# A change to a kernel

A Trainium2 kernel in raw Bass. Each change is traced through the code before it is run; then its result is given, and at the end why.

## The inputs

From the reference program:

~~~python
kernel_name = 'mk_xattn_ffn_d4_seqx_r4_557b29'
~~~

The reference program's inputs, by name, type and shape:

~~~text
x: float32 [4, 512, 256]
ctx_1024: float32 [4, 512, 256]
mask_BxSxS2_ff0: float32 [4, 512, 512]
L0_xattn_Wq: float32 [256, 256]
L0_xattn_Wk: float32 [256, 256]
L0_xattn_Wv: float32 [256, 256]
L0_xattn_Wo: float32 [256, 256]
L0_ffn_attention_mask: float32 [4, 1, 1024, 1024]
L0_ffn_position_ids: int32 [4, 1024]
L0_ffn_router_w: float32 [256, 1]
L0_ffn_router_b: float32 [1]
L0_ffn_wq: float32 [256, 256]
L0_ffn_wk: float32 [256, 256]
L0_ffn_wv: float32 [256, 256]
L0_ffn_wo: float32 [256, 256]
L0_ffn_w1: float32 [256, 1024]
L0_ffn_w2: float32 [1024, 256]
L0_ffn_ln1: float32 [256]
L0_ffn_ln2: float32 [256]
L1_ffn_clip_x: float32 [1]
L1_ffn_clip_down: float32 [1]
L1_ffn_w_gate: float32 [704, 256]
L1_ffn_w_up: float32 [704, 256]
L1_ffn_w_down: float32 [256, 704]
L2_xattn_Wq: float32 [256, 256]
L2_xattn_bq: float32 [256]
L2_xattn_Wk: float32 [256, 256]
L2_xattn_bk: float32 [256]
L2_xattn_Wv: float32 [256, 256]
L2_xattn_bv: float32 [256]
L2_xattn_Wo: float32 [256, 256]
L2_xattn_bo: float32 [256]
L2_ffn_w_router: float32 [8, 256]
L2_ffn_w1_stack: float32 [8, 256, 256]
L2_ffn_w2_stack: float32 [8, 256, 256]
L2_ffn_ws1: float32 [512, 256]
L2_ffn_ws2: float32 [256, 512]
L3_xattn_ln_g: float32 [256]
L3_xattn_ln_b: float32 [256]
L3_xattn_cln_g: float32 [256]
L3_xattn_cln_b: float32 [256]
L3_xattn_Wq: float32 [256, 1024]
L3_xattn_Wkv: float32 [256, 128]
L3_xattn_Wout: float32 [1024, 256]
L3_xattn_W1: float32 [256, 2048]
L3_xattn_W2: float32 [1024, 256]
L3_ffn_gate_w: float32 [8, 256]
L3_ffn_w1: float32 [8, 256, 704]
L3_ffn_w2: float32 [8, 704, 256]
L3_ffn_w3: float32 [8, 256, 704]
~~~

## The kernel

This version passes the check below. Parts that the changes do not touch are left out, as marked.

~~~python
from contextlib import ExitStack
import concourse.bass as bass
from concourse import mybir
ALU = mybir.AluOpType
ACT = mybir.ActivationFunctionType
AX = mybir.AxisListType.X
F32 = mybir.dt.float32
F16 = mybir.dt.float16
BF16 = mybir.dt.bfloat16
I32 = mybir.dt.int32
P = 128
B = 4
S = 512
D = 256
TT = S // P
DC = D // P
NEG = -3.0e38
ROUND = 12582912.0
# ... lines 19 to 32 stand in the diff
    def __init__(self, eng, sem, base=0):
        self.eng, self.sem, self.base, self.n = eng, sem, base, 0
    def __call__(self, ins):
        self.n += 1
        ins.then_inc(self.sem, 1)
        self.eng.wait_ge(self.sem, self.base + self.n)
# ... lines 39 to 41 left out
        self.sem, self.names, self.next = sem, names, 0
# ... lines 43 to 46 left out
    def wait(self, eng, name, it=0):
# ... lines 48 to 50 left out
    def __init__(self, st, tag="", eps=1e-5):
        self.st, self.nc, self.core, self.eps = st, st.nc, st.core, eps
# ... lines 53 to 83 left out
        self.nc, self.dram = nc, dram
# ... lines 85 to 87 left out
        self.ps = ctx.enter_context(nc.psum_tensor("ps", [P, 8, S], F32))
def load_stage(core):
    nc = core.nc
    with Stage(core, "load") as st:
# ... lines 92 to 98 left out
        def _(pool):
# ... lines 100 to 102 left out
            nc.gpsimd.affine_select(out=core.ident[:], in_=core.ident[:], compare_op=ALU.not_equal, fill=1.0,
                                    base=0, pattern=[[-1, P]], channel_multiplier=1).then_inc(made, 1)
# ... lines 105 to 112 left out
def transpose_tokens(nc, core, src, bank, c, inc):
    for j in range(TT):
        last = nc.tensor.transpose(core.ps[:, bank, j * P:(j + 1) * P], src[:, j, c * P:(c + 1) * P], core.ident[:])
    last.then_inc(inc, 1)
def sigmoid_attention_stage(core):
    nc, dram = core.nc, core.dram
# ... lines 119 to 138 stand in the diff
        @block.sync
        def _(sp):
# ... lines 141 to 146 stand in the diff
        @block.gpsimd
        def _(pool):
            with pool.Fori(0, B) as b:
                norm.pool(pool, b)
        @block.tensor
# ... lines 152 to 158 stand in the diff
                def claim():
                    n = ring[0]
# ... lines 161 to 166 stand in the diff
                        last = nc.tensor.matmul(core.ps[:, bank, :], w[:, c, g * P:(g + 1) * P], rhs[:, c, :],
                                                start=(c == 0), stop=(c == DC - 1))
                    last.then_inc(ring_full, 1)
                pe.wait_ge(ctx_in, b * 16 + 16)
                for g in range(HG):
                    project(wk, g, ctxT)
                for j in range(TT):
                    bank = claim()
                    for c in range(DC):
                        last = nc.tensor.matmul(core.ps[:, bank, :], ctxT[:, c, j * P:(j + 1) * P], wv[:, c, :],
                                                start=(c == 0), stop=(c == DC - 1))
                    last.then_inc(ring_full, 1)
# ... lines 179 to 212 stand in the diff
                        last = nc.tensor.matmul(core.ps[:, bank, 0:D], oT[:, g, j * P:(j + 1) * P], wo[:, g, :],
# ... lines 214 to 250 stand in the diff
    HALF = 64
    T2 = 2
    H, HD = 16, 16
    HG, STRIP = 4, 32
    F = 1024
    FT = F // P
    NA = D + 2
    with Stage(core, "l0f") as st:
# ... lines 259 to 267 left out
        base = st.sb("slot_base", [B, 1])
# ... lines 269 to 289 left out
        qT, kT = (st.sb(n, [P, HG, T2 * P]) for n in ("qT", "kT"))
        prob = st.sb("prob", [P, H, P])
# ... lines 292 to 294 left out
        oT = st.sb("oT", [P, DC, T2 * P])
# ... lines 296 to 298 left out
        small_in, weights_in, mask_in = st.sem("small_in"), st.sem("weights_in"), st.sem("mask_in")
# ... lines 300 to 315 left out
        def _(sp):
            sp.dma_start(rw[:], dram["l0f_rw"].to_broadcast([P, D])).then_inc(small_in, 16)
            sp.dma_start(rb[:], dram["l0f_rb"].to_broadcast([P, 1])).then_inc(small_in, 16)
            sp.dma_start(freq[:], dram["rope_freq"].to_broadcast([P, HD // 2])).then_inc(small_in, 16)
            sp.dma_start(pos[:], dram["pos"]).then_inc(small_in, 16)
            sp.dma_start(base[:], dram["slot_base"]).then_inc(small_in, 16)
            sp.dma_start(ln1[:], dram["l0f_ln1"]).then_inc(small_in, 16)
            sp.dma_start(ln2[:], dram["l0f_ln2"]).then_inc(small_in, 16)
            for dst, name in ((wq, "l0f_wq"), (wk, "l0f_wk"), (wv, "l0f_wv"), (wo, "l0f_wo"), (w1, "l0f_w1"), (w2, "l0f_w2")):
                sp.dma_start(dst[:], dram[name].rearrange("(c p) n -> p c n", p=P)).then_inc(weights_in, 16)
# ... lines 326 to 351 left out
        def _(pe):
            ident = core.ident
            ps = core.ps
            pe.sem_inc(mask_used, 1)
# ... lines 356 to 375 left out
            with pe.Fori(0, B) as b:
# ... lines 377 to 384 left out
                pe.sem_inc(mask_used, 1)
# ... lines 386 to 399 left out
            pe.wait_ge(weights_in, 16 * 6)
# ... lines 401 to 417 left out
            for t in range(T2):
                ve_s.wait(pe, "kT")
                if t:
                    ve_s.wait(pe, "o0")
                for r in range(4):
                    for g in range(HG):
                        last = nc.tensor.matmul(ps[:, 2 + r, g * P:(g + 1) * P],
                                                qT[r * STRIP:(r + 1) * STRIP, g, t * P:(t + 1) * P],
                                                kT[r * STRIP:(r + 1) * STRIP, g, t * P:(t + 1) * P], start=True, stop=True,
                                                tile_position=(r * STRIP, 0))
                pe_s.done(last, f"scores{t}")
                ve_s.wait(pe, f"probs{t}")
# ... lines 430 to 441 left out
            ve_s.wait(pe, "oT")
# ... lines 443 to 470 left out
        def _(dve):
            ps = core.ps
            V = nc.vector
            dve.sem_inc(half_free, 1)
# ... lines 475 to 565 left out
            for bank, dst, name in ((3, q, "q"), (4, k, "k")):
                pe_s.wait(dve, name)
                for t in range(T2):
                    src = ps[:, bank, t * D:(t + 1) * D].rearrange("p (h d) -> p h d", h=H)
# ... lines 570 to 609 left out
            pe_s.wait(dve, "oT")
            ve_s.done(V.tensor_copy(oT[:], ps[:, 7, :].rearrange("p (c s) -> p c s", c=DC)), "oT")
# ... lines 612 to 627 left out
def causal_attention_stage(core):
    nc, dram = core.nc, core.dram
    SCALE = D ** -0.5
    with Stage(core, "l1x") as st:
        norm = Norm(st)
        xn = st.sb("xn", [P, TT, D])
        xnT = st.sb("xnT", [P, DC, S])
        ctx = st.sb("ctx", [P, 2, TT, D])
        ctxT = st.sb("ctxT", [P, 2, DC, S])
        future = st.sb("future", [P, P])
        prob = st.sb("prob", [P, TT, S])
# ... lines 639 to 650 left out
        def _(sp):
            with sp.Fori(0, B // 2) as pair:
                for i in range(2):
                    sp.wait_ge(row_used, pair * 2 + i + 1)
                    sp.dma_start(ctx[:, i, :, :], dram["ctx"][pair * 2 + i].rearrange("(j p) d -> p j d", p=P)).then_inc(ctx_in[i], 16)
                    sp.dma_start(ctxT[:, i, :, :], dram["ctxT"][pair * 2 + i].rearrange("(c p) s -> p c s", p=P)).then_inc(ctx_in[i], 16)
        @block.gpsimd
        def _(pool):
            nc.gpsimd.memset(future[:], 0.0).then_inc(zeroed, 1)
            pool.wait_ge(zeroed, 1)
            nc.gpsimd.affine_select(out=future[:], in_=future[:], compare_op=ALU.is_ge, fill=NEG,
                                    base=0, pattern=[[-1, P]], channel_multiplier=1).then_inc(future_made, 1)
# ... lines 663 to 665 left out
        def _(pe):
            ps = core.ps
            pe.sem_inc(row_used, 2)
            with pe.Fori(0, B // 2) as pair:
                for i in range(2):
# ... lines 671 to 699 left out
                    pe.sem_inc(row_used, 1)
# ... lines 701 to 709 left out
        def _(dve):
            ps, V = core.ps, nc.vector
            dve.wait_ge(future_made, 1)
            with dve.Fori(0, B) as b:
# ... lines 714 to 716 left out
                for q in range(TT):
                    pe_s.wait(dve, f"scores{q}", b)
                    own = ps[:, q, q * P:(q + 1) * P]
# ... lines 720 to 734 left out
def quantised_ffn_stage(core):
    nc, dram = core.nc, core.dram
    F = 704
    FT = -(-F // P)
    rows = [min(P, F - f * P) for f in range(FT)]
    QMAX = 127.0
    SLOTS = 3
    with Stage(core, "l1f") as st:
# ... lines 743 to 765 left out
        own, whole, scale, inv = (st.sb(n, [P, 2]) for n in ("own", "whole", "scale", "inv"))
        part = st.sb("part", [P, TT, D])
        small_in, weights_in = st.sem("small_in"), st.sem("weights_in")
# ... lines 769 to 782 left out
        def _(sp):
            for n in ("gate", "up"):
                sp.dma_start(wraw[n][:, 0:FT - 1, :], dram[f"l1f_{n}"][0:(FT - 1) * P, :].rearrange("(f p) d -> p f d", p=P)
                             ).then_inc(weights_in, 16)
                sp.dma_start(wraw[n][0:rows[-1], FT - 1, :], dram[f"l1f_{n}"][(FT - 1) * P:F, :]).then_inc(weights_in, 16)
# ... lines 788 to 801 left out
        def _(act):
            act.wait_ge(small_in, 32)
            nc.scalar.activation(ratio[:], clip[:], ACT.Sigmoid).then_inc(act_ratio, 1)
            with act.Fori(0, B) as b:
                for f, m in enumerate(rows):
                    act.wait_ge(both_full, b * FT + f + 1)
                    act.wait_ge(hidden_ready, b * FT + max(f + 1, SLOTS))
                    nc.scalar.activation(silu[0:m, f % SLOTS, :], core.ps[0:m, 2 * (f % SLOTS), :], ACT.Silu,
                                         scale=gate_scale[0:m, f:f + 1]).then_inc(silu_ready, 1)
# ... lines 811 to 855 left out
        def _(dve):
# ... lines 857 to 880 left out
            for n in ("gate", "up", "down"):
                tiles = [(c, P) for c in range(DC)] if n == "down" else list(enumerate(rows))
                for f, m in tiles:
# ... lines 884 to 887 left out
                    if n != "down":
                        dst = gate_scale if n == "gate" else up_scale
# ... lines 890 to 907 left out
            with dve.Fori(0, B) as b:
# ... lines 909 to 917 left out
                dve.wait_ge(hidden_ready, (b + 1) * FT + SLOTS)
# ... lines 919 to 923 left out
            with dve.Fori(0, B) as b:
                chain = Chain(dve, ve_h, b * 2)
                levels(chain, hq[:], hT[:, :, bass.ds(b * S, S)], inv[:, 1:2], hr[:]).then_inc(hq_ready, 1)
                for j in range(TT):
                    dve.wait_ge(down_full, b * TT + j + 1)
                    V.tensor_tensor(part[:, j, :], ps[:, 6 + j % 2, 0:D], out_row[:], ALU.mult).then_inc(rows_out, 1)
# ... lines 930 to 934 left out
def autocorrelation_stage(core):
    nc, dram = core.nc, core.dram
    BEST = 12
    with Stage(core, "l2x") as st:
        norm = Norm(st)
        xn = st.sb("xn", [P, TT, D])
        xnT = st.sb("xnT", [P, DC, S])
# ... lines 942 to 955 left out
        part = st.sb("part", [P, TT, D])
        rows = dram["delay_rows"]
        weights_in, bias_in, ctx_in, ctx_used = (st.sem(n) for n in ("weights_in", "bias_in", "ctx_in", "ctx_used"))
# ... lines 959 to 973 left out
        def _(sp):
            for dst, name in ((wq, "l2x_Wq"), (wk, "l2x_Wk"), (wv, "l2x_Wv"), (wo, "l2x_Wo"),
                              (basis, "dft_basis"), (inverse, "dft_inverse")):
                sp.dma_start(dst[:], dram[name].rearrange("(c p) n -> p c n", p=P)).then_inc(weights_in, 16)
            for dst, name in ((bq, "l2x_bq"), (bk, "l2x_bk"), (bv, "l2x_bv"), (bo, "l2x_bo")):
                sp.dma_start(dst[:], dram[name].to_broadcast([P, D])).then_inc(bias_in, 16)
            with sp.Fori(0, B) as b:
                sp.wait_ge(ctx_used, b + 1)
                sp.dma_start(ctxT[:], dram["ctxT"][b].rearrange("(c p) s -> p c s", p=P)).then_inc(ctx_in, 16)
            ve_m.wait(sp, "gain")
            for i in range(2):
                sp.dma_start(rows[:, i * S:(i + 1) * S], gain[:]).then_inc(rows_out, 16)
            sp.wait_ge(rows_out, 32)
            for b in range(B):
                for j in range(TT):
                    src = bass.AP(tensor=rows.tensor, offset=b * 2 * S + S - j * P - (P - 1), ap=[[1, P], [1, S]])
                    sp.dma_start(circulant[:, b, j, :], src).then_inc(circulant_in, 16)
            with sp.Fori(0, B) as b:
                sp.wait_ge(ctx_used, b + 1 + B)
# ... lines 993 to 1006 left out
        def _(pe):
            ps = core.ps
            pe.sem_inc(ctx_used, 1)
            pe.wait_ge(weights_in, 16 * 6)
            with pe.Fori(0, B) as b:
# ... lines 1012 to 1028 left out
                pe.sem_inc(ctx_used, 1)
# ... lines 1030 to 1040 left out
            with pe.Fori(0, B) as b:
# ... lines 1042 to 1050 left out
                pe.sem_inc(ctx_used, 1)
# ... lines 1052 to 1064 left out
        def _(dve):
# ... lines 1066 to 1096 left out
            with dve.Fori(0, B) as b:
# ... lines 1098 to 1108 left out
                V.tensor_tensor(rows_now, rows_now, part[:], ALU.add).then_inc(summed, 1)
                dve.wait_ge(summed, b + 1)
class Router:
    def __init__(self, st, name):
        self.st, self.nc, self.core, self.w_name = st, st.nc, st.core, name
        self.norm = Norm(st)
        self.xn = st.sb("xn", [P, TT, D])
        self.xnT = st.sb("xnT", [P, DC, S])
# ... lines 1117 to 1119 left out
        self.probs = st.sb("probs", [P, B * TT, 16])
# ... lines 1121 to 1135 left out
        nc, ps = self.nc, self.core.ps
# ... lines 1137 to 1150 left out
    def scalar(self, act):
        nc = self.nc
        with act.Fori(0, B) as b:
            self.ve.wait(act, "xT", b)
            nc.scalar.activation(self.xT[:, b, :, :], self.xnT[:], ACT.Copy).then_inc(self.kept, 1)
        act.wait_ge(self.centred, 1)
        nc.scalar.activation(self.logits[:], self.logits[:], ACT.Exp).then_inc(self.exp_done, 1)
    def vector(self, dve):
        V, ps = self.nc.vector, self.core.ps
# ... lines 1160 to 1170 left out
        shape = [P, B * TT, 8]
# ... lines 1172 to 1189 left out
def relu_experts_stage(core):
    nc, dram = core.nc, core.dram
    E, FT = 10, 2
    ROUND_E = 2
    UNITS = ROUND_E * B
    with Stage(core, "l2f") as st:
# ... lines 1196 to 1201 left out
        weights_in = [st.sem(f"weights_in{i}") for i in range(ROUND_E)]
# ... lines 1203 to 1207 left out
        def _(sp):
            router.sync(sp)
            with sp.Fori(0, E // ROUND_E) as r:
                for i in range(ROUND_E):
                    sp.wait_ge(weights_used[i], r + 1)
                    sp.dma_start(w1[:, i, :, :], dram["l2f_w1"][r * ROUND_E + i].rearrange("(c p) f -> p c f", p=P)
                                 ).then_inc(weights_in[i], 16)
                    sp.dma_start(w2[:, i, :, :], dram["l2f_w2"][r * ROUND_E + i].rearrange("(c p) f -> p c f", p=P)
                                 ).then_inc(weights_in[i], 16)
# ... lines 1217 to 1220 left out
        def _(pe):
            ps = core.ps
            for i in range(ROUND_E):
                pe.sem_inc(weights_used[i], 1)
            router.tensor(pe)
            with pe.Fori(0, E // ROUND_E) as r:
                def up(u):
                    i, b = divmod(u, B)
                    if b == 0:
                        pe.wait_ge(weights_in[i], r * 32 + 32)
# ... lines 1231 to 1237 left out
                def down(u):
# ... lines 1239 to 1246 left out
                    if b == B - 1:
                        pe.wait_ge(rows_done, (r * UNITS + u) * TT + TT + 4)
                        pe.sem_inc(weights_used[i], 1)
# ... lines 1250 to 1255 left out
        def _(act):
            act.sem_inc(relu_ready, 4)
# ... lines 1258 to 1266 left out
        def _(dve):
            ps, V = core.ps, nc.vector
            dve.sem_inc(hidden_ready, 4)
            dve.sem_inc(rows_done, 4)
# ... lines 1271 to 1276 left out
            with dve.Fori(0, E // ROUND_E) as r:
# ... lines 1278 to 1285 left out
                def add(u):
                    i, b = divmod(u, B)
                    for j in range(TT):
# ... lines 1289 to 1291 left out
                        V.scalar_tensor_tensor(out=core.x[:, t, :], in0=ps[:, 4 + j, 0:D],
                                               scalar=weight[:, t, bass.ds(r * ROUND_E + i, 1)], in1=core.x[:, t, :],
                                               op0=ALU.mult, op1=ALU.add).then_inc(rows_done, 1)
# ... lines 1295 to 1299 left out
def gated_experts_stage(core):
    nc, dram = core.nc, core.dram
    E, F = 8, 704
    FT = -(-F // P)
    rows = [min(P, F - f * P) for f in range(FT)]
    ROUND_E = 2
    UNITS = ROUND_E * B
    with Stage(core, "l3f") as st:
# ... lines 1308 to 1310 left out
        score = st.sb("score", [P, E, B * TT])
# ... lines 1312 to 1316 left out
        weights_in = [st.sem(f"weights_in{i}") for i in range(ROUND_E)]
# ... lines 1318 to 1325 left out
        def _(sp):
# ... lines 1327 to 1330 left out
            with sp.Fori(0, E // ROUND_E) as r:
                for i in range(ROUND_E):
                    e = r * ROUND_E + i
                    sp.wait_ge(weights_used[i], r + 1)
                    for dst, name in ((w1, "l3f_w1"), (w3, "l3f_w3")):
                        sp.dma_start(dst[:, i, :, :], dram[name][e].rearrange("(c p) f -> p c f", p=P)
                                     ).then_inc(weights_in[i], 16)
                    sp.dma_start(scores[:, i, :, :], dram["score_rows"][bass.ds(e, 1), :].to_broadcast([P, B * S])
                                 ).then_inc(weights_in[i], 16)
                    sp.dma_start(w2[:, i, 0:FT - 1, :], dram["l3f_w2"][e, 0:(FT - 1) * P, :].rearrange("(f p) d -> p f d", p=P)
                                 ).then_inc(weights_in[i], 16)
                    sp.dma_start(w2[0:rows[-1], i, FT - 1, :], dram["l3f_w2"][e, (FT - 1) * P:F, :]).then_inc(weights_in[i], 16)
# ... lines 1343 to 1346 left out
        def _(pe):
            ps = core.ps
            for i in range(ROUND_E):
                pe.sem_inc(weights_used[i], 1)
            router.tensor(pe)
            pe.wait_ge(scores_ready, 1)
            nc.tensor.transpose(ps[:, 3, 0:P], score[:].rearrange("p e t -> p (e t)"), core.ident[:]).then_inc(scoreT_full, 1)
            pe.wait_ge(scoreT_ready, 1)
            with pe.Fori(0, E // ROUND_E) as r:
                def up(u):
                    i, b = divmod(u, B)
                    if b == 0:
                        pe.wait_ge(weights_in[i], r * 80 + 80)
# ... lines 1360 to 1368 left out
                def down(u):
# ... lines 1370 to 1377 left out
                    if b == B - 1:
                        pe.wait_ge(rows_done, (r * UNITS + u) * TT + TT + 4)
                        pe.sem_inc(weights_used[i], 1)
# ... lines 1381 to 1396 left out
        def _(dve):
            ps, V = core.ps, nc.vector
            dve.sem_inc(hidden_ready, 2)
            dve.sem_inc(rows_done, 4)
# ... lines 1401 to 1405 left out
            with dve.Fori(0, E // ROUND_E) as r:
                def scale(u):
                    i, b = divmod(u, B)
                    if b == 0:
                        dve.wait_ge(weights_in[i], r * 80 + 80)
# ... lines 1411 to 1422 left out
                def add(u):
# ... lines 1424 to 1438 left out
def parallel_attention_stage(core):
    nc, dram = core.nc, core.dram
    H, HD = 16, 64
    HP = H // 2
    FT = 8
    UNITS = H * TT
    LAG_T, LAG_O = 3, 4
    RING = 2 * DC + 2 + HP + HP + HP + TT
    with Stage(core, "l3x") as st:
        norm1, norm2, normc = Norm(st), Norm(st, "_again"), Norm(st, "_ctx")
        wq, w1 = st.sb("wq", [P, DC, H * HD]), st.sb("w1", [P, DC, 2 * FT * P])
        wk, wv = st.sb("wk", [P, DC, P]), st.sb("wv", [P, DC, HD])
        wout, w2 = st.sb("wout", [P, HP, D]), st.sb("w2", [P, FT, D])
        gains = st.sb("gains", [P, 4, DC])
        xn = st.sb("xn", [P, TT, D])
# ... lines 1454 to 1462 stand in the diff
        prob, probT = st.sb("prob", [P, 4, S]), st.sb("probT", [P, 4, S])
        neg_max, total, inv = (st.sb(n, [P, H, TT]) for n in ("neg_max", "total", "inv"))
        o = st.sb("o", [P, TT, H, HD])
# ... lines 1466 to 1472 stand in the diff
        copied = [st.sem("probT_by_act"), st.sem("probT_by_vector")]
        block = st.block()
        @block.sync
        def _(sp):
            for dst, name in ((wq, "l3x_wq"), (wk, "l3x_wk"), (wv, "l3x_wv"), (w1, "l3x_w1"), (wout, "l3x_wout"), (w2, "l3x_w2")):
                sp.dma_start(dst[:], dram[name].rearrange("(c p) n -> p c n", p=P)).then_inc(weights_in, 16)
            sp.dma_start(gains[:], dram["l3x_gains"]).then_inc(small_in, 16)
            with sp.Fori(0, B) as b:
                sp.wait_ge(batch_done, b + 1)
                sp.dma_start(ctx[:], dram["ctx"][b].rearrange("(j p) d -> p j d", p=P)).then_inc(ctx_in, 16)
# ... lines 1483 to 1490 left out
        def _(pe):
            ps = core.ps
            pe.sem_inc(batch_done, 1)
            pe.sem_inc(turned, 4)
            pe.sem_inc(out_done, 4)
            pe.wait_ge(weights_in, 16 * 6)
            with pe.Fori(0, B) as b:
                ring = [0]
                def claim():
                    n = ring[0]
                    ring[0] += 1
                    pe.wait_ge(ring_free, b * RING + n + 1)
                    return 6 + n % 2
                def emptied():
                    pe.wait_ge(ring_free, b * RING + ring[0] + 2)
# ... lines 1506 to 1510 left out
                bank = claim()
                for c in range(DC):
                    last = nc.tensor.matmul(ps[:, bank, :], wk[:, c, :], cnT[:, c, :], start=(c == 0), stop=(c == DC - 1))
                last.then_inc(ring_full, 1)
                bank = claim()
# ... lines 1516 to 1519 left out
                last.then_inc(ring_full, 1)
                for g in range(HP):
                    bank = claim()
                    for c in range(DC):
                        last = nc.tensor.matmul(ps[:, bank, :], wq[:, c, g * P:(g + 1) * P], xnT[:, c, :],
                                                start=(c == 0), stop=(c == DC - 1))
                    last.then_inc(ring_full, 1)
                for f in range(FT):
                    pe.wait_ge(hidden_ready, b * FT + max(f + 1, 3))
                    for i in range(2):
                        for c in range(DC):
                            last = nc.tensor.matmul(ps[:, 2 * (f % 3) + i, :], w1[:, c, (i * FT + f) * P:(i * FT + f + 1) * P],
                                                    xnT[:, c, :], start=(c == 0), stop=(c == DC - 1))
                    last.then_inc(both_full, 1)
                emptied()
                pe.wait_ge(hidden_ready, (b + 1) * FT + 3)
# ... lines 1536 to 1545 stand in the diff
                        pe.wait_ge(copied[t % 2], b * (UNITS // 2) + t // 2 + 1)
                        for s in range(TT):
                            last = nc.tensor.transpose(ps[:, 2 + t % 4, s * P:(s + 1) * P], prob[:, t % 4, s * P:(s + 1) * P],
                                                       core.ident[:])
                        last.then_inc(turned, 1)
                    n = u - LAG_O
                    if n >= 0:
                        h, j = divmod(n, TT)
                        if n % (2 * TT) == 0:
                            bank = claim()
                        pe.wait_ge(copied[n % 2], b * (UNITS // 2) + n // 2 + 1 + 2)
                        at = ((h % 2) * TT + j) * HD
                        for s in range(TT):
                            last = nc.tensor.matmul(ps[:, bank, at:at + HD], probT[:, n % 4, s * P:(s + 1) * P], v[:, s, :],
                                                    start=(s == 0), stop=(s == TT - 1))
                        last.then_inc(out_done, 1)
                emptied()
                for g in range(HP):
                    bank = claim()
                    for j in range(TT):
                        last = nc.tensor.transpose(ps[:, bank, j * P:(j + 1) * P], o[:, j, 2 * g:2 * g + 2, :], core.ident[:])
                    last.then_inc(ring_full, 1)
                emptied()
# ... lines 1569 to 1575 stand in the diff
                    last.then_inc(ring_full, 1)
                emptied()
                pe.sem_inc(batch_done, 1)
                assert ring[0] == RING
        @block.scalar
        def _(act):
            ps = core.ps
# ... lines 1583 to 1588 stand in the diff
                    nc.scalar.activation(silu[:, f % 3, :], ps[:, 2 * (f % 3) + 1, :], ACT.Silu).then_inc(silu_ready, 1)
                for u in range(UNITS + LAG_T):
                    if u < UNITS:
                        act.wait_ge(biased_ready, b * UNITS + u + 1 + 2)
                        act.wait_ge(turned, b * UNITS + u + 1)
                        nc.scalar.activation(prob[:, u % 4, :], biased[:, u % 4, :], ACT.Exp, scale=-1.0,
# ... lines 1595 to 1597 left out
                    if t >= 0 and t % 2 == 0:
                        act.wait_ge(turned, b * UNITS + t + 1 + 4)
                        act.wait_ge(out_done, b * UNITS + t + 1)
                        nc.scalar.activation(probT[:, t % 4, :], ps[:, 2 + t % 4, :], ACT.Copy).then_inc(copied[0], 1)
        @block.vector
        def _(dve):
            ps, V = core.ps, nc.vector
            dve.sem_inc(ring_free, 2)
            dve.sem_inc(hidden_ready, 3)
            dve.sem_inc(biased_ready, 2)
            dve.sem_inc(copied[1], 2)
            dve.wait_ge(small_in, 16)
            with dve.Fori(0, B) as b:
                ring, full = [0], [0]
                def take():
                    ring[0] += 1
                    full[0] += 1
                    dve.wait_ge(ring_full, b * (RING - HP) + full[0])
                    return 6 + (ring[0] - 1) % 2
                norm1.vector(dve, b, lambda j: core.x[:, b * TT + j, :], lambda j: xn[:, j, :], xn_ready)
                dve.wait_ge(xn_ready, b + 1)
                norm2.vector(dve, b, lambda j: xn[:, j, :], lambda j: xn2[:, j, :], xn2_ready)
                dve.wait_ge(ctx_in, b * 16 + 16)
                normc.vector(dve, b, lambda j: ctx[:, j, :], lambda j: ctx[:, j, :], cn_ready)
                for k, dst in enumerate((xnT, cnT)):
# ... lines 1623 to 1632 stand in the diff
                dve.wait_ge(mask_in, b * 16 + 16)
                def rows(g):
                    ring[0] += 1
                    bank = 6 + (ring[0] - 1) % 2
                    dve.wait_ge(out_done, b * UNITS + 2 * TT * (g + 1) + 4)
                    V.reciprocal(inv[:, 2 * g:2 * g + 2, :], total[:, 2 * g:2 * g + 2, :]).then_inc(inv_ready, 1)
                    dve.wait_ge(inv_ready, b * HP + g + 1)
                    for i in range(2):
                        last = V.tensor_tensor(o[:, :, 2 * g + i, :],
                                               ps[:, bank, i * TT * HD:(i + 1) * TT * HD].rearrange("p (j d) -> p j d", d=HD),
                                               inv[:, 2 * g + i, :].unsqueeze(2).to_broadcast([P, TT, HD]), ALU.mult)
                    last.then_inc(ring_free, 1)
                for u in range(UNITS + LAG_T):
                    if u < UNITS:
                        h, j = divmod(u, TT)
                        dve.wait_ge(scores_full, b * UNITS + u + 1)
                        dve.wait_ge(exp_done, b * UNITS + u + 1)
                        dve.nop(nofuse=True)
                        V.tensor_tensor_reduce(out=biased[:, u % 4, :], in0=ps[:, u % 2, :], in1=mask[:, j, :], scale=-1.0,
                                               scalar=3.0e38, op0=ALU.add, op1=ALU.min,
# ... lines 1653 to 1655 left out
                        dve.wait_ge(turned, b * UNITS + t + 1 + 4)
                        dve.wait_ge(out_done, b * UNITS + t + 1)
                        V.tensor_copy(probT[:, t % 4, :], ps[:, 2 + t % 4, :]).then_inc(copied[1], 1)
                    n = u - LAG_T - 3
                    if n >= 0 and n % (2 * TT) == 2 * TT - 1:
# ... lines 1661 to 1667 stand in the diff
def build(nc, dram, out):
    with ExitStack() as ctx:
        core = Core(nc, ctx, dram)
        load_stage(core)
        sigmoid_attention_stage(core)
# ... lines 1673 to 1676 left out
        relu_experts_stage(core)
        parallel_attention_stage(core)
        gated_experts_stage(core)
        store_stage(core, out)
def lay_out(inputs):
# ... lines 1682 to 1695 stand in the diff
        "l0x_wo": strips(a["L0_xattn_Wo"]).T,
    }
    arrays |= {
        "pos": a["L0_ffn_position_ids"][:, 0:S].reshape(B, TT, P).transpose(2, 0, 1).reshape(P, B * TT),
        "attention_mask": a["L0_ffn_attention_mask"][:, 0, 0:S, 0:S],
        "slot_base": np.array([[0], [64], [0], [64]], np.float32),
        "rope_freq": (np.float32(1) / np.float32(10000) ** (np.arange(0, 16, 2, dtype=np.float32) / np.float32(16)))[None],
        "l0f_rw": a["L0_ffn_router_w"].T,
        "l0f_rb": a["L0_ffn_router_b"][None],
        "l0f_ln1": a["L0_ffn_ln1"].reshape(DC, P).T,
        "l0f_ln2": a["L0_ffn_ln2"].reshape(DC, P).T,
# ... lines 1707 to 1746 left out
def kernel(**inputs):
# ... lines 1748 to 1751 left out
    dram = {k: nc.dram_tensor(f"in_{k}", v.shape, mybir.dt.from_np(v.dtype), kind="ExternalInput").ap()
            for k, v in arrays.items()}
    out = nc.dram_tensor("out_x", (B, S, D), F32, kind="ExternalOutput").ap()
    dram["delay_rows"] = nc.dram_tensor("delay_rows", (B, 2 * S), F32).ap()
    dram["score_rows"] = nc.dram_tensor("score_rows", (8, B * S), F32).ap()
# ... lines 1757 to 1759 left out
~~~

## The check

Each version is built for the chip and then run in the instruction-level simulator with its race detector on. The run must end, and the outputs must be finite and agree with the reference within bounds. A version can fail by a data race, a semaphore race, a deadlock, NaN or inf, wrong values, a read of memory that it has not written, or a refusal by the build. The simulator fills memory that was never written with NaN and refuses most reads of bytes that still belong to an earlier tile.

## Change 1, to the kernel above

~~~diff
--- before.py
+++ after.py
@@ -19,14 +19,18 @@
 class Stage:
     def __init__(self, core, name):
         self.core, self.nc, self.name, self.ctx = core, core.nc, name, ExitStack()
+        self.sems = []
     def __enter__(self):
         return self
     def __exit__(self, *exc):
-        return self.ctx.__exit__(*exc)
+        done = self.ctx.__exit__(*exc)
+        self.nc.clear_and_free_semaphores(self.sems)
+        return done
     def sb(self, name, shape, dt=F32):
         return self.ctx.enter_context(self.nc.sbuf_tensor(f"{self.name}_{name}", shape, dt))
     def sem(self, name):
-        return self.ctx.enter_context(self.nc.semaphore(f"{self.name}_{name}"))
+        self.sems.append(self.nc.alloc_semaphore(f"{self.name}_{name}"))
+        return self.sems[-1]
     def block(self):
         return self.ctx.enter_context(self.nc.Block())
 class Chain:
@@ -119,20 +123,27 @@
     HG = 4
     UNITS = HG * TT * 2
     SLOTS = 3
+    LATE = 2
     RING = DC + 3 * HG + HG + TT
+    HALF = 16
     with Stage(core, "l0x") as st:
         norm = Norm(st)
         wq, wk, wv = (st.sb(n, [P, DC, HG * P]) for n in ("wq", "wk", "wv"))
         wo = st.sb("wo", [P, HG, D])
+        lo_rows = st.sb("lo_rows", [P, 1])
         xn = st.sb("xn", [P, TT, D])
         xnT = st.sb("xnT", [P, DC, S])
         ctxT = st.sb("ctxT", [P, DC, S])
-        kT, qT, oT = (st.sb(n, [P, HG, S]) for n in ("kT", "qT", "oT"))
-        v = st.sb("v", [P, TT, HG * P])
+        k_hi, k_lo, q_hi, q2 = (st.sb(n, [P, HG, S], F16) for n in ("k_hi", "k_lo", "q_hi", "q2"))
+        oT = st.sb("oT", [P, HG, S])
+        v = st.sb("v", [P, TT, 4 * HG, 2, HALF], F16)
         prob = st.sb("prob", [P, SLOTS, 2, S])
+        p_hi, p_lo = (st.sb(n, [P, SLOTS, 2, S], F16) for n in ("p_hi", "p_lo"))
         weights_in, ctx_in, ctx_used = st.sem("weights_in"), st.sem("ctx_in"), st.sem("ctx_used")
         xn_ready, ring_full, ring_free = st.sem("xn_ready"), st.sem("ring_full"), st.sem("ring_free")
+        hi_ready = st.sem("hi_ready")
         scores_ready, probs_ready, probs_used = st.sem("scores_ready"), st.sem("probs_ready"), st.sem("probs_used")
+        p_hi_ready, p_lo_ready = st.sem("p_hi_ready"), st.sem("p_lo_ready")
         block = st.block()
         def ring_bank(n):
             return 6 + n % 2
@@ -141,6 +152,7 @@
             for dst, name in ((wk, "l0x_wk"), (wq, "l0x_wq"), (wv, "l0x_wv")):
                 sp.dma_start(dst[:], dram[name].rearrange("(c p) n -> p c n", p=P)).then_inc(weights_in, 16)
             sp.dma_start(wo[:], dram["l0x_wo"].rearrange("(g p) n -> p g n", p=P)).then_inc(weights_in, 16)
+            sp.dma_start(lo_rows[:], dram["lo_rows"]).then_inc(weights_in, 16)
             with sp.Fori(0, B) as b:
                 sp.wait_ge(ctx_used, b + 1)
                 sp.dma_start(ctxT[:], dram["ctxT"][b].rearrange("(c p) s -> p c s", p=P)).then_inc(ctx_in, 16)
@@ -152,7 +164,7 @@
         def _(pe):
             pe.sem_inc(ctx_used, 1)
             pe.sem_inc(probs_used, SLOTS)
-            pe.wait_ge(weights_in, 64)
+            pe.wait_ge(weights_in, 80)
             with pe.Fori(0, B) as b:
                 base = b * RING
                 ring = [0]
@@ -161,6 +173,8 @@
                     ring[0] += 1
                     pe.wait_ge(ring_free, base + n + 1)
                     return ring_bank(n)
+                def emptied():
+                    pe.wait_ge(ring_free, base + ring[0] + 2)
                 def project(w, g, rhs):
                     bank = claim()
                     for c in range(DC):
@@ -179,34 +193,38 @@
                 pe.wait_ge(xn_ready, b + 1)
                 for c in range(DC):
                     transpose_tokens(nc, core, xn, claim(), c, ring_full)
-                pe.wait_ge(ring_free, base + ring[0] + 2)
+                emptied()
+                pe.sem_inc(ctx_used, 1)
                 for g in range(HG):
                     project(wq, g, xnT)
-                pe.wait_ge(ring_free, base + ring[0] + 2)
+                emptied()
                 units = [(g, j, h) for g in range(HG) for j in range(TT) for h in range(2)]
                 def score(u):
                     g, j, h = units[u]
                     pe.wait_ge(probs_ready, b * UNITS + max(u + 1, SLOTS))
                     for i in range(2):
                         r = 32 * (2 * h + i)
-                        last = nc.tensor.matmul(core.ps[:, 2 * (u % SLOTS) + i, :], kT[r:r + 32, g, j * P:(j + 1) * P],
-                                                qT[r:r + 32, g, :], start=True, stop=True)
+                        for part, k in enumerate((k_hi, k_lo)):
+                            last = nc.tensor.matmul(core.ps[:, 2 * (u % SLOTS) + i, :], k[r:r + 32, g, j * P:(j + 1) * P],
+                                                    q2[r:r + 32, g, :], start=(part == 0), stop=(part == 1))
                     last.then_inc(scores_ready, 1)
-                score(0)
-                score(1)
+                for u in range(SLOTS):
+                    score(u)
                 for u, (g, j, h) in enumerate(units):
-                    if u + 2 < UNITS:
-                        score(u + 2)
+                    if u + SLOTS < UNITS:
+                        score(u + SLOTS)
                     if (j, h) == (0, 0):
                         bank = claim()
-                    pe.wait_ge(probs_ready, b * UNITS + u + 1 + SLOTS)
-                    for i in range(2):
-                        r = 32 * (2 * h + i)
-                        last = nc.tensor.matmul(core.ps[r:r + 32, bank, :], v[:, j, g * P + r:g * P + r + 32],
-                                                prob[:, u % SLOTS, i, :], start=(j == 0), stop=(j == TT - 1),
-                                                tile_position=(0, r))
+                    pe.wait_ge(p_lo_ready, b * UNITS + u + 1 + SLOTS)
+                    for part, probs in enumerate((p_hi, p_lo)):
+                        for i in range(2):
+                            head = 2 * h + i
+                            r = 32 * head
+                            last = nc.tensor.matmul(core.ps[r:r + 32, bank, :], v[:, j, 4 * g + head, :, :],
+                                                    probs[:, u % SLOTS, i, :], start=(j == 0 and part == 0),
+                                                    stop=(j == TT - 1 and part == 1), tile_position=(0, r))
                     last.then_inc(probs_used, 1)
-                pe.wait_ge(ring_free, base + ring[0] + 2)
+                emptied()
                 for j in range(TT):
                     bank = claim()
                     for g in range(HG):
@@ -214,37 +232,74 @@
                                                 start=(g == 0), stop=(g == HG - 1))
                     last.then_inc(ring_full, 1)
                 assert ring[0] == RING
-                pe.sem_inc(ctx_used, 1)
         @block.scalar
         def _(act):
             act.sem_inc(probs_ready, SLOTS)
             with act.Fori(0, B) as b:
+                def hi(n, dst, src):
+                    act.wait_ge(ring_full, b * (RING - HG) + n + 1)
+                    nc.scalar.activation(dst, src(core.ps[:, ring_bank(n), :]), ACT.Copy).then_inc(hi_ready, 1)
+                for g in range(HG):
+                    hi(g, k_hi[:, g, :], lambda full: full)
+                for j in range(TT):
+                    hi(HG + j, v[:, j, :, 0, :], lambda full: full.rearrange("p (h a d) -> p h a d", a=2, d=HALF)[:, :, 0, :])
+                for g in range(HG):
+                    hi(HG + TT + DC + g, q_hi[:, g, :], lambda full: full)
                 for u in range(UNITS):
                     act.wait_ge(scores_ready, b * UNITS + u + 1)
-                    act.wait_ge(probs_used, b * UNITS + max(u + 1, SLOTS))
+                    act.wait_ge(p_lo_ready, b * UNITS + max(u + 1, SLOTS))
                     nc.scalar.activation(prob[:, u % SLOTS, :, :], core.ps[:, 2 * (u % SLOTS):2 * (u % SLOTS) + 2, :],
                                          ACT.Sigmoid, scale=0.25).then_inc(probs_ready, 1)
         @block.vector
         def _(dve):
+            V = nc.vector
             dve.sem_inc(ring_free, 2)
+            dve.sem_inc(p_lo_ready, SLOTS)
+            dve.wait_ge(weights_in, 80)
             with dve.Fori(0, B) as b:
-                ring, full = [0], [0]
+                ring, full, his = [0], [0], [0]
                 def take():
                     ring[0] += 1
                     full[0] += 1
                     dve.wait_ge(ring_full, b * (RING - HG) + full[0])
                     return ring_bank(ring[0] - 1)
+                def take_split():
+                    his[0] += 1
+                    bank = take()
+                    dve.wait_ge(hi_ready, b * (2 * HG + TT) + his[0])
+                    return bank
                 norm.vector(dve, b, lambda j: core.x[:, b * TT + j, :], lambda j: xn[:, j, :], xn_ready)
-                for dst in (kT, v, xnT, qT):
-                    for g in range(dst.shape[1]):
-                        nc.vector.tensor_copy(dst[:, g, :], core.ps[:, take(), :]).then_inc(ring_free, 1)
                 for g in range(HG):
+                    V.tensor_tensor(k_lo[:, g, :], core.ps[:, take_split(), :], k_hi[:, g, :], ALU.subtract
+                                    ).then_inc(ring_free, 1)
+                for j in range(TT):
+                    own = core.ps[:, take_split(), :].rearrange("p (h a d) -> p h a d", a=2, d=HALF)[:, :, 1, :]
+                    V.tensor_tensor(v[:, j, :, 1, :], own, v[:, j, :, 0, :], ALU.subtract).then_inc(ring_free, 1)
+                for c in range(DC):
+                    V.tensor_copy(xnT[:, c, :], core.ps[:, take(), :]).then_inc(ring_free, 1)
+                for g in range(HG):
+                    V.scalar_tensor_tensor(out=q2[:, g, :], in0=q_hi[:, g, :], scalar=lo_rows[:, 0:1],
+                                           in1=core.ps[:, take_split(), :], op0=ALU.mult, op1=ALU.add).then_inc(ring_free, 1)
+                def rows(g):
                     ring[0] += 1
                     dve.wait_ge(probs_used, b * UNITS + SLOTS + (g + 1) * UNITS // HG)
-                    nc.vector.tensor_copy(oT[:, g, :], core.ps[:, ring_bank(ring[0] - 1), :]).then_inc(ring_free, 1)
+                    V.tensor_copy(oT[:, g, :], core.ps[:, ring_bank(ring[0] - 1), :]).then_inc(ring_free, 1)
+                for u in range(UNITS + 1):
+                    if u < UNITS:
+                        dve.wait_ge(probs_ready, b * UNITS + u + 1 + SLOTS)
+                        dve.wait_ge(probs_used, b * UNITS + max(u + 1, SLOTS))
+                        V.tensor_copy(p_hi[:, u % SLOTS, :, :], prob[:, u % SLOTS, :, :]).then_inc(p_hi_ready, 1)
+                    if u >= 1:
+                        n = u - 1
+                        dve.wait_ge(p_hi_ready, b * UNITS + n + 1)
+                        V.tensor_tensor(p_lo[:, n % SLOTS, :, :], prob[:, n % SLOTS, :, :], p_hi[:, n % SLOTS, :, :],
+                                        ALU.subtract).then_inc(p_lo_ready, 1)
+                        if n % (UNITS // HG) == LATE and n > LATE:
+                            rows(n // (UNITS // HG) - 1)
+                rows(HG - 1)
                 for j in range(TT):
-                    nc.vector.tensor_tensor(core.x[:, b * TT + j, :], core.x[:, b * TT + j, :],
-                                            core.ps[:, take(), 0:D], ALU.add).then_inc(ring_free, 1)
+                    V.tensor_tensor(core.x[:, b * TT + j, :], core.x[:, b * TT + j, :],
+                                    core.ps[:, take(), 0:D], ALU.add).then_inc(ring_free, 1)
 def mixture_of_depths_stage(core):
     nc, dram = core.nc, core.dram
     K = S // 8
@@ -1454,9 +1509,10 @@
         xn2 = st.sb("xn2", [P, TT, D])
         xnT, cnT = st.sb("xnT", [P, DC, S]), st.sb("cnT", [P, DC, S])
         ctx, mask = st.sb("ctx", [P, TT, D]), st.sb("mask", [P, TT, S])
-        kT = st.sb("kT", [P, S])
+        k_hi, k_lo = st.sb("k_hi", [P, S], F16), st.sb("k_lo", [P, S], F16)
         v = st.sb("v", [P, TT, HD])
-        qT = st.sb("qT", [P, HP, S])
+        q2 = st.sb("q2", [P, H, S], F16)
+        oT = st.sb("oT", [P, HP, S])
         silu = st.sb("silu", [P, 3, S])
         hT = st.sb("hT", [P, FT, S])
         biased = st.sb("biased", [P, 4, S])
@@ -1466,7 +1522,7 @@
         weights_in, small_in, ctx_in, mask_in = (st.sem(n) for n in ("weights_in", "small_in", "ctx_in", "mask_in"))
         batch_done = st.sem("batch_done")
         xn_ready, xn2_ready, cn_ready = st.sem("xn_ready"), st.sem("xn2_ready"), st.sem("cn_ready")
-        ring_full, ring_free = st.sem("ring_full"), st.sem("ring_free")
+        ring_full, ring_free, hi_ready = st.sem("ring_full"), st.sem("ring_free"), st.sem("hi_ready")
         both_full, silu_ready, hidden_ready = st.sem("both_full"), st.sem("silu_ready"), st.sem("hidden_ready")
         scores_full, biased_ready, exp_done = st.sem("scores_full"), st.sem("biased_ready"), st.sem("exp_done")
         turned, out_done, inv_ready = st.sem("turned"), st.sem("out_done"), st.sem("inv_ready")
@@ -1536,10 +1592,11 @@
                 for u in range(UNITS + LAG_O):
                     if u < UNITS:
                         h, j = divmod(u, TT)
-                        r = HD * (h % 2)
                         pe.wait_ge(biased_ready, b * UNITS + u + 1)
-                        nc.tensor.matmul(ps[:, u % 2, :], qT[r:r + HD, h // 2, j * P:(j + 1) * P], kT[r:r + HD, :],
-                                         start=True, stop=True).then_inc(scores_full, 1)
+                        for part, k in enumerate((k_hi, k_lo)):
+                            last = nc.tensor.matmul(ps[:, u % 2, :], q2[:, h, j * P:(j + 1) * P], k[:],
+                                                    start=(part == 0), stop=(part == 1))
+                        last.then_inc(scores_full, 1)
                     t = u - LAG_T
                     if 0 <= t < UNITS:
                         pe.wait_ge(exp_done, b * UNITS + t + 1 + 4)
@@ -1569,7 +1626,7 @@
                 for j in range(TT):
                     bank = claim()
                     for g in range(HP):
-                        nc.tensor.matmul(ps[:, bank, 0:D], qT[:, g, j * P:(j + 1) * P], wout[:, g, :], start=(g == 0), stop=False)
+                        nc.tensor.matmul(ps[:, bank, 0:D], oT[:, g, j * P:(j + 1) * P], wout[:, g, :], start=(g == 0), stop=False)
                     for f in range(FT):
                         last = nc.tensor.matmul(ps[:, bank, 0:D], hT[:, f, j * P:(j + 1) * P], w2[:, f, :],
                                                 start=False, stop=(f == FT - 1))
@@ -1583,6 +1640,15 @@
             act.sem_inc(exp_done, 4)
             act.sem_inc(copied[0], 2)
             with act.Fori(0, B) as b:
+                act.wait_ge(ring_full, b * (RING - HP) + 2 * DC + 1)
+                nc.scalar.activation(k_hi[:], ps[:, 6 + 2 * DC % 2, :], ACT.Copy).then_inc(hi_ready, 1)
+                for g in range(HP):
+                    n = 2 * DC + 2 + g
+                    act.wait_ge(ring_full, b * (RING - HP) + n + 1)
+                    for i in range(2):
+                        last = nc.scalar.activation(q2[0:HD, 2 * g + i, :], ps[i * HD:(i + 1) * HD, 6 + n % 2, :], ACT.Copy,
+                                                    scale=HD ** -0.5)
+                    last.then_inc(hi_ready, 1)
                 for f in range(FT):
                     act.wait_ge(both_full, b * FT + f + 1)
                     act.wait_ge(hidden_ready, b * FT + max(f + 1, 3))
@@ -1623,10 +1689,18 @@
                     for c in range(DC):
                         V.tensor_scalar(dst[:, c, :], ps[:, take(), :], gains[:, 2 * k, c:c + 1], gains[:, 2 * k + 1, c:c + 1],
                                         ALU.mult, ALU.add).then_inc(ring_free, 1)
-                V.tensor_copy(kT[:], ps[:, take(), :]).then_inc(ring_free, 1)
+                bank = take()
+                dve.wait_ge(hi_ready, b * (HP + 1) + 1)
+                V.tensor_tensor(k_lo[:], ps[:, bank, :], k_hi[:], ALU.subtract).then_inc(ring_free, 1)
                 V.tensor_copy(v[:], ps[:, take(), 0:TT * HD].rearrange("p (j d) -> p j d", j=TT)).then_inc(ring_free, 1)
                 for g in range(HP):
-                    V.tensor_scalar(qT[:, g, :], ps[:, take(), :], HD ** -0.5, None, ALU.mult).then_inc(ring_free, 1)
+                    bank = take()
+                    dve.wait_ge(hi_ready, b * (HP + 1) + g + 2)
+                    for i in range(2):
+                        last = V.scalar_tensor_tensor(out=q2[HD:P, 2 * g + i, :], in0=ps[i * HD:(i + 1) * HD, bank, :],
+                                                      scalar=HD ** -0.5, in1=q2[0:HD, 2 * g + i, :],
+                                                      op0=ALU.mult, op1=ALU.subtract)
+                    last.then_inc(ring_free, 1)
                 for f in range(FT):
                     dve.wait_ge(silu_ready, b * FT + f + 1)
                     V.tensor_tensor(hT[:, f, :], silu[:, f % 3, :], ps[:, 2 * (f % 3), :], ALU.mult).then_inc(hidden_ready, 1)
@@ -1661,7 +1735,7 @@
                         rows(n // (2 * TT))
                 rows(HP - 1)
                 for g in range(HP):
-                    V.tensor_copy(qT[:, g, :], ps[:, take(), :]).then_inc(ring_free, 1)
+                    V.tensor_copy(oT[:, g, :], ps[:, take(), :]).then_inc(ring_free, 1)
                 for j in range(TT):
                     V.tensor_tensor(core.x[:, b * TT + j, :], core.x[:, b * TT + j, :], ps[:, take(), 0:D], ALU.add
                                     ).then_inc(ring_free, 1)
@@ -1682,14 +1756,13 @@
     import numpy as np
     a = {k: np.asarray(v) for k, v in inputs.items()}
     def strips(w):
-        out = np.zeros((D, 16, 32), w.dtype)
-        out[:, :, 0:16] = w.reshape(D, 16, 16)
-        return out.reshape(D, 512)
+        return np.repeat(w.reshape(D, 16, 1, 16), 2, 2).reshape(D, 512)
     arrays = {
         "x": a["x"],
         "ctx": a["ctx_1024"],
         "ctxT": a["ctx_1024"].transpose(0, 2, 1),
         "ctxT_back": a["ctx_1024"].transpose(0, 2, 1).reshape(B, D, TT, P)[:, :, :, ::-1].reshape(B, D, S),
+        "lo_rows": np.where(np.arange(P) % 32 < 16, 0.0, -1.0).astype(np.float32)[:, None],
         "l0x_wq": strips(a["L0_xattn_Wq"].T),
         "l0x_wk": strips(a["L0_xattn_Wk"].T),
         "l0x_wv": strips(a["L0_xattn_Wv"].T),
~~~

### Trace

1. The diff, hunk by hunk.
- `Stage`: semaphores come from `alloc_semaphore`, and `clear_and_free_semaphores` runs after the stack exits.
- l0x buffers: fp16 `k_hi, k_lo, q_hi, q2, v, p_hi, p_lo`, fp32 `oT, lo_rows`, and semaphores `hi_ready, p_hi_ready, p_lo_ready`.
- l0x sync and tensor: a fifth weight DMA, wait 80, `ctx_used` moved earlier, two-part scores, three scores ahead, two-part attention.
- l0x scalar and vector: `hi` copies, subtractions, the p split, and `rows` inside the loop.
- l3x: `k_hi, k_lo, q2, oT` and `hi_ready`, with two-part scores over 128 rows.
- `lay_out`: `strips` repeats instead of padding with zeros, and `lo_rows` is new.

2. `Stage.__exit__`. The stack closes first, so the block ends before the clear. What the block's exit and the clear emit is not printed. The old `nc.semaphore` contexts also released after the block, being entered before it. Nothing printed shows a clear beside a live wait.

3. Arithmetic of l0x scores. `np.repeat(w.reshape(D,16,1,16),2,2)` puts each head's 16 columns twice in its strip of 32. `lo_rows` is 0 on the first 16 rows and -1 on the next, so `q_hi*lo_rows + q` gives q rounded to fp16 on the first half and q - q_hi on the second. k_hi and k_lo hold both copies. The two matmuls sum to (q_hi+q_lo)(k_hi+k_lo), accumulated in fp32. Right, to about 22 bits.

4. Arithmetic of l0x attention. `v[:, j, :, 0, :]` is hi and `[..., 1, :]` is own minus hi. The slice `v[:, j, 4*g+head, :, :]` is 2*16 = 32 contiguous columns, matching 32 output rows. The output has v_hi rows then v_lo rows, and `l0x_wo`, from the same `strips`, has each row twice, so the projection adds them. Head order is unchanged, and p_hi + p_lo restores p.

5. Ring counts in l0x. RING = 2+12+4+4 = 22, and ring_full rises 18 per trip: k 4, v 4, xnT 2, q 4, output 4. ACT waits n+1 with n = 0..3, 4..7 and 10..13, and 4+4+2 = 10 is the first q. RING is even, so bank parity holds across trips. `hi_ready` rises 12 = 2*HG+TT per trip, and `take_split` is called 4+4+4 times. The counts agree.

6. Do ACT and DVE collide in a ring bank? The Trainium skill's PSUM page says even two reads in one bank and quadrant collide. DVE waits for `hi_ready` before reading bank n, while ACT can move only to n+1, in the other bank. Bank n is refilled only after DVE's `ring_free`, which follows ACT's read. No overlap.

7. Slots, with UNITS = 32. `probs_ready` and `p_lo_ready` start at 3.
- Scores 0, 1, 2 wait for b*32+3, meaning the previous trip is over. Score 3 waits for 4: ACT has read unit 0's banks.
- ACT unit 3 waits for `p_lo_ready` 4, so DVE has finished prob slot 0. The p_hi read is earlier, through the `p_hi_ready` wait.
- DVE p_hi of unit 3 waits for `probs_used` 4: PE unit 0 is done with both p slots.
- PE unit u waits for `p_lo_ready` u+4, which is p_lo of u.
- At the end, DVE u = 32 does only n = 31.

8. Is there a cycle through `rows`? It is called at n = 10, 18, 26 with g = 0, 1, 2, then g = 3 after the loop. `rows(0)` needs PE units 0..7, which need p_lo 7, already issued. PE's claim at u = 16 needs g = 0's bank freed, which came at n = 10. Scores up to 10, needed before PE unit 7, wait for ACT unit 7, which needs only p_lo 4. No cycle.

9. Do column tiles clear one another? Heads 0..3 write 32-row quadrants; start is set only at j = 0, part 0 of each head. On the skill's account the zero region is bank times quadrant, so each sum keeps its bits. Score row tiles use separate banks, and a bank returns to another row tile only after ACT's read. Safe.

10. Reuse across trips. ACT's next k_hi follows its last sigmoid, hence all scores. ACT's v hi waits for a ring_full that PE raises after the attention of the previous trip; the skill's TensorE page says matmuls complete in program order, and `emptied()` already waited for the rows. The DVE's v_lo comes after `probs_used` reached the end. `ctx_used` now follows `emptied()` at base+12, when k and v projections have been consumed, so ctxT is free. Initial 1 plus one per trip serves `b + 1`.

11. Is `lo_rows` loaded before use? Five DMAs of 16 make 80, the total for this semaphore, and both PE and DVE wait for 80. The mixed add has one PSUM input, and the fp16 outputs lie in SBUF. Legal.

12. l3x values. The old score paired `kT[r:r+HD]` with r = 0 or 64 for the same single k head, so both halves must already hold k. q2 has hi in 0..63 and q*scale - hi in 64..127; the 128-row product with k_hi and k_lo is the full sum.

13. l3x operands and counts. DVE reads PSUM at partition 0 or 64 and SBUF at 0, writing 64. The hang rule and NCC_IBIR297 concern two SBUF inputs; here only one is in SBUF. k is n = 4, `6 + 2 * DC % 2` = 6; v is 5, q is 6+g. Ring_full rises 34-8 = 26 per trip. `hi_ready` rises 9, waited as 1 and g+2. The bank argument of step 6 repeats.

14. l3x ordering. PE's `emptied()` before the scores covers q2 and k_lo, and ACT's parts through DVE's waits. Next-trip ACT writes follow exps that depended on all scores. `oT` is written after the takes and read after `emptied()`; its rewrite follows the output takes. ACT's new waits need only projections PE issues before the FFN, so the FFN cannot block them.

15. Space in l3x. q2 is 16 KiB, as qT was; oT adds 16 KiB. Printed buffers with core.x and ident come to about 183 KiB against 208 usable. Three `Norm` scratches are left out, so the total cannot be formed, though room remains.

16. Weighing. No fault was found. The riskiest new access is ACT overwriting prob and DVE overwriting p_hi/p_lo, closed by the waits on `p_lo_ready` and `probs_used` with `max(u + 1, SLOTS)`. The semaphore clear and the unseen scratch are the remaining doubt. A pass is forecast.

Verdict before the run: it passes the check (chance of passing: 83 in 100).

### Result

The version failed with a semaphore race.

~~~text
SemaphoreRace: SP (I-80) increments semaphore 102:l0x_weights_in from 0 to 16 but is not ordered after Pool (I-76), which cleared it: on hardware the increment may land before that and be discarded.
~~~

## Trying a fix

The message sets SP's increment of `l0x_weights_in`, number 102, from 0 to 16 (I-80) against Pool's clear (I-76). `build` calls `sigmoid_attention_stage` straight after `load_stage`, so the clear is likely the one at the exit of `load`. The added line `self.nc.clear_and_free_semaphores(self.sems)` stands after `self.ctx.__exit__(*exc)`, so the end of the block precedes the clear but nothing follows it. The freed number 102 goes to the next stage, where SP issues its weight DMAs at once, with no wait that Pool satisfies. A late clear can discard the 16, and then the waits for 80 never pass. The repair can hold every engine until Pool has cleared. One barrier in `Stage.__exit__` covers all stages, including early `sem_inc` calls such as PE's on `ctx_used`.

~~~diff
--- before.py
+++ after.py
@@ -26,4 +26,5 @@
         done = self.ctx.__exit__(*exc)
         self.nc.clear_and_free_semaphores(self.sems)
+        self.nc.all_engine_barrier()
         return done
     def sb(self, name, shape, dt=F32):
~~~

The barrier follows the clear on Pool and precedes each engine's first instruction of the next stage, so SP's DMA increments and the `sem_inc` calls on reused numbers are ordered after it. No count or buffer changes. The risks are that the barrier call, not used in the printed code, is refused, that an increment late in some stage is not ordered before the clear, or that the new arithmetic hides a second fault. The trace makes the last one unlikely. Chance of passing: 85 in 100.

The patched version passed the check.

The run confirms that ordering every engine after the clear removes the race and that the build takes the call; the patched version was not run on a chip. The patch cures the fault. It gives up any overlap of the next stage's first work with the clear, at every stage, the last one included, where no printed stage follows. That the clear is `load`'s rests on left-out lines, as the try's "likely" grants.

## Why change 1 failed

The rule that decides the case is in the message: a cleared semaphore may be incremented again only by an instruction ordered after the clear. A chip is exposed too: the skill's overview says engines run in parallel and synchronize only through semaphores.

Before the change, each semaphore was an `nc.semaphore` context on the stage's stack, released inside `self.ctx.__exit__`, and that version passed. What this release emits is not printed, so the protection it gave cannot be read off the code.

The trace in hindsight. Step 2 went wrong. It closed with "Nothing printed shows a clear beside a live wait" and tested only a wait against the clear; an increment can race with it as well. The hunk prints `return done` directly after the clear, so asking what orders the clear before the next stage's first increment on another engine would have found the fault. Comparing with the old `nc.semaphore` contexts settled nothing, since what those emit is not printed. Step 16 called the clear remaining doubt without following it.

Step 15 does not show how its figure of about 183 KiB is summed; the printed buffers do come to about that, and neither run turned on space. Step 11's count of 80 holds only if none of the five increments is discarded; the barrier in the patched version secures that.

To carry over. When a change clears and frees semaphores between stages, check what orders the clear on its engine before the first increment, on any other engine, of a semaphore that may reuse the number; a barrier ahead of the clear does not do it.
